# A change to a kernel

A Trainium2 kernel in raw Bass. Each change is traced through the code before it is run; then its result is given, and at the end why.

## The inputs

The reference program's inputs, by name, type and shape:

~~~text
x: float32 [50000, 96]
src: int32 [50000]
dst: int32 [50000]
edge_attr_32: float32 [50000, 32]
L0_gnn_W: float32 [96, 96]
L0_gnn_b: float32 [96]
L1_gnn_W1_msg: float32 [96, 96]
L1_gnn_W1_edge: float32 [32, 96]
L1_gnn_W1_root: float32 [96, 96]
L1_gnn_b1: float32 [96]
L1_gnn_W2_msg: float32 [96, 96]
L1_gnn_W2_edge: float32 [32, 96]
L1_gnn_W2_root: float32 [96, 96]
L1_gnn_b2: float32 [96]
L2_gnn_W: float32 [96, 96]
L2_gnn_b: float32 [96]
L3_gnn_W: float32 [96, 96]
L3_gnn_att_src: float32 [96]
L3_gnn_att_dst: float32 [96]
L3_gnn_bias: float32 [96]
~~~

## The kernel

This version passes the check below. Parts that the changes do not touch are left out, as marked.

~~~python
import numpy as np
import concourse.bass as bass
from concourse import mybir
from contextlib import ExitStack
F32 = mybir.dt.float32
I32 = mybir.dt.int32
F16 = mybir.dt.float16
ALU = mybir.AluOpType
ACT = mybir.ActivationFunctionType
D = 96
DE = 32
Q = 8
# ... lines 13 to 16 left out
K = 391
# ... lines 18 to 20 left out
NCH = (K + Q - 1) // Q
FIX = K
TR = EP + 128
YW = D + 2
COUNT, ROW = D, D + 1
BITS = 9
BIG = 1.0e38
FAR = 1 << 20
WHOLE = 1.5 * (1 << 23)
LN_EPS = 1e-5
MSG_EPS = 1e-7
# ... lines 32 to 37 stand in the diff
class Stage(ExitStack):
    def __init__(self, nc):
        super().__init__()
        self.nc, self.sems = nc, []
    def sem(self, name):
        self.sems.append(self.enter_context(self.nc.semaphore(name)))
        return self.sems[-1]
def tiles(c):
    return min(Q, K - c * Q) if c < NCH else 1
def cols(c):
    first = c * Q if c < NCH else FIX
    return slice(first, first + tiles(c))
def rows(table, c):
# ... lines 51 to 58 stand in the diff
    return slice(STARTS[c], STARTS[c + 1])
def part_of(table, c):
    if c < NL:
        return table[0:EP, :].rearrange("(p k) d -> p k d", p=128)[:, span(c), :]
    return table[EP:TR, :].rearrange("(p k) d -> p k d", k=1)
def sums_of(hist, c):
    return hist.rearrange("(p k) d -> p k d", p=128)[:, span(c), :]
# ... lines 66 to 94 stand in the diff
                                     ALU.mult, ALU.add)
            dve.drain()
def rounds(n, s, of):
    return (n - s + of - 1) // of
def clear(sp, sems):
    numbers = sorted(s.num for s in sems)
    firsts = [n for n in numbers if n - 1 not in numbers]
    lasts = [n for n in numbers if n + 1 not in numbers]
    for first, last in zip(firsts, lasts):
# ... lines 104 to 135 left out
def segment_kernel(nc, x, src_k, dst_ext, dst_before, starts, edge_k, W0, b0, W1m, W1e, W1r, b1, W2m, W2e, W2r, b2,
                   Wg, bg, Wa, att, ba, out):
    ctx = ExitStack()
    with ctx:
        def sb(name, shape, dt=F32):
            return ctx.enter_context(nc.sbuf_tensor(name, shape, dt))
        def sem(name):
            return ctx.enter_context(nc.semaphore(name))
# ... lines 144 to 153 left out
        k.sem = sem
        first, second, third, fourth, fifth = (ctx.enter_context(Stage(nc)) for _ in range(5))
        k.ident = sb("ident", [128, 128])
        k.before = sb("before", [128, 128])
# ... lines 158 to 173 left out
        k.through = sb("through", [D, 128])
# ... lines 175 to 186 left out
        layer1(nc, k, third, second, "a", t1, r1, h1, edge_k, W1e, (t2, r2), (W2m, W2r, b2))
        second.close()
        layer1(nc, k, fourth, third, "b", t2, r2, h1b, edge_k, W2e, (t3,), None)
# ... lines 190 to 194 left out
def numbering(nc, k, stage, src_k, dst_ext, x, xraw):
    EXACT = 3
    ctx = ExitStack()
    with ctx:
        def sb(name, shape, dt=F32):
            return ctx.enter_context(nc.sbuf_tensor("nu_" + name, shape, dt))
        def ps(name):
            return ctx.enter_context(nc.psum_tensor("nu_" + name, [128, 512], F32))
        def sem(name):
            return stage.sem("nu_" + name)
# ... lines 205 to 209 left out
        lasts = sb("lasts", [128, K])
# ... lines 211 to 251 left out
        block = ctx.enter_context(nc.Block())
        flat = lambda at: dst_ext[at:at + EP].rearrange("(p j) -> p j", p=128)
        @block.sync
        def _(sp):
# ... lines 256 to 269 left out
        def _(pool):
# ... lines 271 to 301 left out
        def _(dve):
# ... lines 303 to 313 left out
            dve.tensor_tensor(lasts[:, :], upto[:, :], last[:, :], ALU.subtract)
# ... lines 315 to 318 left out
            dve.scalar_tensor_tensor(g[:, :], k.dstf[:, :], offs[:, 0:1], lasts[:, :],
# ... lines 320 to 329 left out
            def amounts():
                dve.memset(g[:, :], 0.0)
                dve.tensor_tensor(fp[:, :], k.pid_k[:, :], offs[:, :], ALU.subtract)
                dve.tensor_tensor(t[:, :], k.next_same[:, :], lasts[:, :], ALU.mult)
# ... lines 334 to 337 left out
            def compress(b):
                step, a, z = 1 << b, amount[:, b % 2, :], amount[:, (b + 1) % 2, :]
# ... lines 340 to 345 left out
                dve.tensor_tensor(z[:, 0:K - step], z[:, 0:K - step], moving[:, step:K], ALU.bitwise_or)
# ... lines 347 to 374 left out
            for b in reversed(range(BITS)):
                step = 1 << b
                dve.copy_predicated(E[:, step:K][:, ::-1], moved[:, b, step:K][:, ::-1], E[:, 0:K - step][:, ::-1])
# ... lines 378 to 383 left out
        def _(act):
# ... lines 385 to 394 left out
        def _(pe):
# ... lines 396 to 410 left out
def entry(nc, k, stage, x, dst_before, starts, xs):
# ... lines 412 to 420 left out
    with ctx:
        def sb(name, shape, dt=F32):
            return ctx.enter_context(nc.sbuf_tensor("en_" + name, shape, dt))
        def ps(name, banks=1):
            return ctx.enter_context(nc.psum_tensor("en_" + name, [128, banks * 512], F32))
        def sem(name):
            return stage.sem("en_" + name)
# ... lines 428 to 440 left out
        after = sb("after", [128, 128])
# ... lines 442 to 454 left out
        width = 2 * HOT * KP
# ... lines 456 to 492 left out
        block = ctx.enter_context(nc.Block())
        @block.sync
        def _(sp):
# ... lines 496 to 514 left out
        def _(pool):
# ... lines 516 to 531 left out
        def _(dve):
# ... lines 533 to 599 left out
            def write_table(i, values):
                dve.tensor_copy(ti[:, 0:K], values)
# ... lines 602 to 605 left out
                dve.tensor_tensor(table[:, i, 0, 0:K], values, low_bits[:, :], ALU.subtract).then_inc(tabled, 1)
# ... lines 607 to 663 left out
        def _(act):
# ... lines 665 to 693 left out
        def _(pe):
# ... lines 695 to 722 left out
            for i in range(2 * TILES):
                if i % TILES == 0:
                    pe.wait_ge(tabled, i // TILES + 1)
                if i >= 2:
                    pe.wait_ge(looked, i - 1)
                tile = i % TILES
                for part in range(2):
                    done = pe.matmul(psL[i % 2][:, 0:KP], turned_hi[:, tile * 128:(tile + 1) * 128],
                                     table[:, i // TILES, part, :], start=part == 0, stop=part == 1)
# ... lines 732 to 738 stand in the diff
            return ctx.enter_context(nc.sbuf_tensor("l0_" + name, shape, dt))
        def ps(name, banks):
            return ctx.enter_context(nc.psum_tensor("l0_" + name, [128, banks * 512], F32))
        def sem(name):
            return stage.sem("l0_" + name)
        w0 = sb("w0", [D, D])
        b0r = sb("b0r", [128, D])
        no_head = sb("no_head", [128, 1])
        w = sb("w", [D + 1, 2 * D])
# ... lines 748 to 753 left out
        shift = sb("shift", [128, 2, Q])
        sT = sb("sT", [D, 2, Q * 128])
        xT = sb("xT", [D + 1, 2, Q * 128])
        tr_out = sb("tr_out", [128, 2, Q, 2 * D])
        psS, psX, psN, psP = ps("psS", 1), ps("psX", 1), ps("psN", 2), ps("psP", 4)
        N = psN[:, :].rearrange("p (q d) -> p q d", q=Q)
        P = psP[:, :].rearrange("p (b d) -> p b d", b=4)
        sums = psN[:, 512:512 + ROW]
        weights = sem("weights")
# ... lines 763 to 769 stand in the diff
        linked = sem("linked")
        carried = sem("carried")
        counted = sem("counted")
        turned_s = sem("turned_s")
        copied_s = sem("copied_s")
        mixed = sem("mixed")
        joined = sem("joined")
        measured = sem("measured")
        rooted = sem("rooted")
# ... lines 779 to 786 left out
        parts = lambda c: [range(a, min(a + HALF, width(c))) for a in range(0, width(c), HALF)]
        LAST = NL + 2
        block = ctx.enter_context(nc.Block())
        @block.sync
        def _(sp):
            clear(sp, old.sems)
            sp.dma_start(w0[:, :], W0).then_inc(weights, 16)
            sp.dma_start(w[0:D, 0:D], Wm).then_inc(weights, 16)
            sp.dma_start(w[0:D, D:2 * D], Wr).then_inc(weights, 16)
            sp.dma_start(w[D:D + 1, D:2 * D], b).then_inc(weights, 16)
            sp.dma_start(b0r[:, :], b0.to_broadcast([128, D])).then_inc(weights, 16)
            raw_rows = xraw.rearrange("(p c q) d -> p c q d", p=128, q=Q)
            def load_raw(c):
                s = c % SLOTS
                if c >= SLOTS:
# ... lines 802 to 817 stand in the diff
                    sp.wait_ge(taken, c + 1)
                    sp.dma_start(part_of(t1, c), tr_out[:, u, 0:n, 0:D]).then_inc(stored[u], 16)
                    sp.dma_start(part_of(r1, c), tr_out[:, u, 0:n, D:2 * D]).then_inc(stored[u], 16)
            for u in range(2):
                sp.wait_ge(stored[u], 32 * rounds(NL + 1, u, 2))
        @block.gpsimd
        def _(pool):
            for c in range(LATE, NCH + 1):
                for q in range(tiles(c)):
                    at = cols(c).start + q
                    pool.indirect_dma_start(k.O[:, at, :], None, x,
# ... lines 829 to 847 stand in the diff
        def _(dve):
            dve.memset(w[D:D + 1, 0:D], 0.0)
            dve.memset(xT[D:D + 1, :, :], 1.0).then_inc(ready, 1)
            dve.wait_ge(weights, 80)
            def chain(c):
                S = tile(c)
                if c < RAW:
                    dve.wait_ge(raw_in[c % SLOTS], 16 * (c // SLOTS + 1))
                    dve.memset(S[:, :, COUNT:YW], 1.0)
                    dve.tensor_tensor(S[:, :, 0:D], S[:, :, 0:D],
                                      k.raw_factor[:, span(c)].unsqueeze(2).to_broadcast([128, Q, D]), ALU.mult)
                else:
                    dve.wait_ge(gathered.of(c), gathered.by(c))
                    dve.tensor_copy(k.src[:, span(c)], S[:, :, ROW])
                dve.drain()
                for q in range(width(c)):
                    at = STARTS[c] + q
                    if at:
# ... lines 866 to 870 left out
                        done.then_inc(linked if q < width(c) - 1 else chained, 1)
            def close():
# ... lines 873 to 875 left out
                dve.tensor_tensor(F[:, 0, 0:ROW], F[:, 0, 0:ROW], sums, ALU.add).then_inc(chained, 1)
            def join(c):
                u, n, v = c % 2, width(c), inv[:, c % 4, 0:width(c)]
                block = STARTS[c] // Q if c < NL else NCH
                if c == NL or STARTS[c] % Q == 0:
# ... lines 881 to 889 left out
                dve.wait_ge(counted, c + 1)
# ... lines 891 to 896 left out
                for q in range(n):
                    at = STARTS[c] + q
                    last = dve.scalar_tensor_tensor(k.O[:, at, :], N[:, q, 0:D], inv[:, c % 4, q:q + 1],
                                                    k.O[:, at, :], ALU.mult, ALU.add)
                last.then_inc(joined, 1)
                dve.drain()
                norm_stats(dve, lambda q: k.O[:, STARTS[c] + q, :], n, st, mv, u, measured)
            def factors(c):
                u, n = c % 2, width(c)
                dve.wait_ge(rooted, c + 1)
                dve.reciprocal(rstd[:, u, 0:n], rstd[:, u, 0:n])
# ... lines 908 to 922 stand in the diff
            dve.drain()
            dve.tensor_tensor(k.nidx[:, FIX:FIX + 1], no_head[:, :], k.nidx[:, FIX:FIX + 1], ALU.add)
        @block.scalar
        def _(act):
            def count(c):
                act.wait_ge(chained, c + 1)
                if c >= 4:
                    act.wait_ge(joined, c - 3)
                act.activation(inv[:, c % 4, 0:width(c)], tile(c)[:, :, COUNT], ACT.Sqrt).then_inc(counted, 1)
# ... lines 932 to 935 left out
            def apply(c):
                act.wait_ge(factored, c + 1)
                own = lambda q: k.O[:, STARTS[c] + q, :]
                norm_apply(act, own, own, rstd, shift, c % 2, width(c)).then_inc(normed, 1)
            def copy(c, i, psum, to, turned, multiplied, copied):
                part = parts(c)[i]
                lanes = slice(part[0] * 128, (part[-1] + 1) * 128)
                act.wait_ge(turned, fours(c) + i + 1)
# ... lines 944 to 960 left out
            for t in range(LAST + 1):
                for i in range(2):
                    if t >= 2 and i < len(parts(t - 2)):
                        copy(t - 2, i, psX, xT, turned_x, multiplied, copied_x)
                    if t < NL + 1 and i < len(parts(t)):
                        copy(t, i, psS, sT, turned_s, mixed, copied_s)
                if t < NL + 1:
                    count(t)
# ... lines 969 to 974 left out
        def _(pe):
            pe.wait_ge(ready, 1)
            pe.wait_ge(weights, 80)
            def turn_half(c, i, psum, tile_of, copied, turned):
                part = parts(c)[i]
                if c + i:
                    pe.wait_ge(copied, fours(c) + i)
                turn(pe, psum, lambda q: tile_of(part[q]), len(part), k.ident).then_inc(turned, 1)
            def turn_s(c, i):
                pe.wait_ge(chained, c + 1)
                turn_half(c, i, psS, lambda q: tile(c)[:, q, 0:D], copied_s, turned_s)
            def turn_x(c, i):
                pe.wait_ge(normed, c + 1)
                turn_half(c, i, psX, lambda q: k.O[:, STARTS[c] + q, :], copied_x, turned_x)
            def mix(c):
                pe.wait_ge(copied_s, fours(c + 1))
                if c >= 1:
                    pe.wait_ge(joined, c)
                for q in range(width(c)):
                    last = pe.matmul(N[:, q, 0:D], sT[:, c % 2, q * 128:(q + 1) * 128], w0[:, :], start=True, stop=True)
                last.then_inc(mixed, 1)
            def multiply(c):
                pe.wait_ge(copied_x, fours(c + 1))
                if c >= 1:
                    pe.wait_ge(taken, c)
                for q in range(width(c)):
                    last = pe.matmul(P[:, q // 2, q % 2 * 2 * D:(q % 2 + 1) * 2 * D],
# ... lines 1002 to 1008 stand in the diff
                for i in range(2):
                    if t >= 2 and i < len(parts(t - 2)):
                        turn_x(t - 2, i)
                    if t < NL + 1 and i < len(parts(t)):
                        turn_s(t, i)
                if t >= 2:
                    multiply(t - 2)
                if t < NL + 1:
                    mix(t)
def layer1(nc, k, stage, old, name, table, root_rows, hist, edge_k, We, to, node):
    first = name == "a"
    SLOTS = 4
    HELD = 3
    PACK = Q // 2
    ctx = ExitStack()
    with ctx:
        def sb(tag, shape, dt=F32):
            return ctx.enter_context(nc.sbuf_tensor(f"l1{name}_{tag}", shape, dt))
        def ps(tag, banks):
            return ctx.enter_context(nc.psum_tensor(f"l1{name}_{tag}", [128, banks * 512], F32))
        def sem(tag):
            return stage.sem(f"l1{name}_{tag}")
# ... lines 1031 to 1034 left out
        edge = sb("edge", [PACK * DE, 2, 128])
# ... lines 1036 to 1046 left out
            mv = sb("mv", [128, 2, Q, 2])
            lg = sb("lg", [128, 2, Q])
            rstd = sb("rstd", [128, 2, Q])
            shift = sb("shift", [128, 2, Q])
            m, leaked = (ps(tag, 2)[:, :].rearrange("p (q d) -> p q d", q=Q)[:, :, 0:D] for tag in ("psM", "psL"))
            t_out = sb("t_out", [128, 2, Q, 2 * D])
        WAYS = 1 if first else 2
        psE = [ps(f"psE{u}", 2) for u in range(WAYS)]
        E = [half[:, :].rearrange("p (q d) -> p q d", q=Q) for half in psE]
        weights = sem("weights")
# ... lines 1057 to 1063 stand in the diff
        edged = sem("edged")
        if first:
            added = sem("added")
        chained = sem("chained")
        linked = sem("linked")
        ends_turned = sem("ends_turned")
        ends_chained = sem("ends_chained")
        carried = sem("carried")
        joined = sem("joined")
        stored = [sem(f"stored{u}") for u in range(2)]
# ... lines 1074 to 1080 left out
        V = lambda c: E[STARTS[c] // Q % WAYS][:, STARTS[c] % Q:STARTS[c] % Q + width(c), 0:D]
        LAST = NL + 1
        block = ctx.enter_context(nc.Block())
        @block.sync
        def _(sp):
            clear(sp, old.sems)
            sp.wait_ge(blank, 1)
            for i in range(PACK):
                sp.dma_start(we[i * DE:(i + 1) * DE, i * D:(i + 1) * D], We).then_inc(weights, 16)
            if first:
                Wm, Wr, b = node
                sp.dma_start(w[0:D, 0:D], Wm).then_inc(weights, 16)
# ... lines 1093 to 1102 stand in the diff
            def store(c):
                u, n = c % 2, width(c)
                if first:
                    sp.wait_ge(taken_t, c + 1)
                    sp.dma_start(part_of(to[0], c), t_out[:, u, 0:n, :]).then_inc(stored[u], 16)
                    sp.wait_ge(taken_r, c + 1)
                    sp.dma_start(part_of(to[1], c), r_out[:, u, 0:n, :]).then_inc(stored[u], 16)
                else:
                    sp.wait_ge(weighted, c + 1)
# ... lines 1112 to 1127 stand in the diff
            for u in range(2):
                sp.wait_ge(stored[u], (32 if first else 16) * rounds(NL + 1, u, 2))
# ... lines 1130 to 1147 stand in the diff
        def _(dve):
            dve.memset(we[:, :], 0.0).then_inc(blank, 1)
            if first:
                dve.memset(w[D:D + 1, 0:D], 0.0)
                dve.memset(xT[D:D + 1, :], 1.0)
            dve.memset(chain_out[:, 0:1], 0.0).then_inc(ready, 1)
            def chain(c):
                S = tile(c)
# ... lines 1156 to 1162 stand in the diff
                else:
                    if c == 0:
                        dve.tensor_copy(S[:, 0, :], by[:, 0, :])
                    dve.drain()
                for q in range(width(c)):
                    at = STARTS[c] + q
                    if at:
                        if q and at > 1:
                            dve.wait_ge(linked, links(c, q - 1))
# ... lines 1172 to 1174 left out
                        done.then_inc(linked if q < width(c) - 1 else chained, 1)
# ... lines 1176 to 1187 left out
            def join(c):
# ... lines 1189 to 1192 left out
                if c < NL:
                    for q in range(n):
                        at = STARTS[c] + q
# ... lines 1196 to 1200 left out
                if first:
                    for q in range(n):
                        last = dve.scalar_tensor_tensor(r[:, q, :], r[:, q, :], LEAK, r[:, q, :], ALU.mult, ALU.max)
                    last.then_inc(joined, 1)
                else:
                    dve.scalar_tensor_tensor(leaked[:, 0:n, :], r, LEAK, r, ALU.mult, ALU.max).then_inc(joined, 1)
                    dve.drain()
                    dve.tensor_tensor(k.O[:, span(c), :], k.O[:, span(c), :], leaked[:, 0:n, :], ALU.add)
                    dve.drain()
                    norm_stats(dve, lambda q: k.O[:, STARTS[c] + q, :], n, st, mv, c % 2, measured)
            def factors(c):
                dve.wait_ge(rooted, c + 1)
                norm_shift(dve, mv, rstd, shift, c % 2, width(c), factored)
            def weigh(c):
                u, n = c % 2, width(c)
                dve.wait_ge(exped, c + 1)
# ... lines 1217 to 1226 stand in the diff
                if not first and t >= NL:
                    weigh(t - 1)
                if t == NL:
# ... lines 1230 to 1237 stand in the diff
        @block.scalar
        def _(act):
            if not first:
                act.preload_act_table_set("natural_log_exp_and_others")
            act.wait_ge(ready, 1)
            def copy(c):
                act.wait_ge(turned, c + 1)
                if c >= 1:
                    act.wait_ge(multiplied, c)
# ... lines 1247 to 1260 left out
            def apply(c):
                u, n = c % 2, width(c)
                act.wait_ge(factored, c + 1)
                own = lambda q: k.O[:, STARTS[c] + q, :]
# ... lines 1265 to 1275 left out
                    if t >= 1:
                        take(t - 1)
                    if t < NL + 1:
                        copy(t)
                elif t >= 1:
                    root(t - 1)
                    apply(t - 1)
        @block.tensor
        def _(pe):
# ... lines 1285 to 1296 stand in the diff
                    if not first:
                        pe.matmul(V(c)[:, a:a + n, :], k.ident[:, :], tile(c)[:, a:a + n, :], start=True, stop=False,
                                  skip_group_check=True)
                    pe.wait_ge(edge_in[at // 4], 16 * (STARTS[c] // Q + 1))
                    mine = we[:, at % PACK * D:(at % PACK + n) * D].rearrange("p (q d) -> p q d", q=n)
                    pe.matmul(V(c)[:, a:a + n, :], edge[:, at // PACK, :], mine,
                              start=first, stop=True, skip_group_check=not first).then_inc(edged, 1)
            def close():
                pe.wait_ge(chained, NL)
# ... lines 1306 to 1308 left out
            def turn_rows(c):
                pe.wait_ge(joined, c + 1)
# ... lines 1311 to 1321 left out
            for t in range(LAST + 1):
                if first and t >= 1:
                    multiply(t - 1)
                for c in entering(t + 1):
# ... lines 1326 to 1330 left out
def layer2(nc, k, stage, old, table, hist, t4, Wg, bg, Wa, att, ba):
    SLOTS = 3
    W2 = 2 * D
    ctx = ExitStack()
    with ctx:
        def sb(name, shape, dt=F32):
            return ctx.enter_context(nc.sbuf_tensor("l2_" + name, shape, dt))
        def ps(name, banks):
            return ctx.enter_context(nc.psum_tensor("l2_" + name, [128, banks * 512], F32))
        def sem(name):
            return stage.sem("l2_" + name)
# ... lines 1342 to 1359 left out
        W4 = D + 2
        PACK = 5
        P0 = psP[:, 0:PACK * W4].rearrange("p (q d) -> p q d", q=PACK)
        P1 = psP[:, 512:512 + (Q - PACK) * W4].rearrange("p (q d) -> p q d", q=Q - PACK)
        sums = psT[:, 512:512 + W2]
        def parts(n):
            return [(0, min(n, PACK), P0)] + ([(PACK, n, P1)] if n > PACK else [])
        weights = sem("weights")
        ready = sem("ready")
# ... lines 1369 to 1375 stand in the diff
        carried = sem("carried")
        copied = sem("copied")
        inverted = sem("inverted")
        joined = sem("joined")
        turned_v = sem("turned_v")
        copied_v = sem("copied_v")
        mixed = sem("mixed")
        added = sem("added")
        measured = sem("measured")
# ... lines 1385 to 1395 left out
        LAST = NL + LATE + 5
        block = ctx.enter_context(nc.Block())
        @block.sync
        def _(sp):
            clear(sp, old.sems)
            sp.dma_start(wg[0:D, :], Wg).then_inc(weights, 16)
            sp.dma_start(wg[D:D + 1, :], bg).then_inc(weights, 16)
            sp.dma_start(w4[0:D, 0:D], Wa).then_inc(weights, 16)
            sp.dma_start(att_in[:, :], att).then_inc(weights, 16)
# ... lines 1405 to 1413 stand in the diff
                    sp.dma_start(part_of(t4, c), t_out[:, u, 0:n, :]).then_inc(stored[u], 16)
            for u in range(2):
                sp.wait_ge(stored[u], 16 * rounds(NL + 1, u, 2))
# ... lines 1417 to 1434 stand in the diff
        def _(dve):
            dve.memset(w4[D:D + 1, :], 0.0).then_inc(ready, 1)
            dve.memset(vT[D:D + 1, :], 1.0)
            dve.memset(xT[D:D + 1, :], 1.0).then_inc(ready, 1)
            dve.wait_ge(set_up, 1)
            dve.tensor_copy(waT[:, :], psT[0:D, 0:D]).then_inc(widened, 1)
            dve.wait_ge(set_up, 2)
            dve.tensor_copy(w4[0:D, D:D + 2], psX[0:D, 0:2]).then_inc(widened, 1)
            def chain(c):
                S = tile(c)
                dve.wait_ge(gathered.of(c), gathered.by(c))
                dve.drain()
                for q in range(width(c)):
                    at = STARTS[c] + q
                    if at:
# ... lines 1450 to 1454 left out
                        done.then_inc(linked if q < width(c) - 1 else chained, 1)
            def close():
# ... lines 1457 to 1460 left out
                dve.tensor_tensor(F[:, 0, :], F[:, 0, :], carry[:, :], ALU.add).then_inc(chained, 1)
# ... lines 1462 to 1465 left out
            def join(c):
# ... lines 1467 to 1469 left out
                if c < NL:
                    for q in range(n):
                        at = STARTS[c] + q
# ... lines 1473 to 1476 left out
                last.then_inc(joined, 1)
            def measure(c):
                u, n = c % 2, width(c)
                dve.wait_ge(mixed, c + 1)
                dve.tensor_tensor(k.O[:, span(c), :], k.O[:, span(c), :], N[:, 0:n, 0:D], ALU.add).then_inc(added, 1)
                dve.drain()
                norm_stats(dve, lambda q: k.O[:, STARTS[c] + q, :], n, st, mv, u, measured)
# ... lines 1484 to 1489 left out
            for t in range(LAST + 1):
# ... lines 1491 to 1494 left out
                for c in entering(t):
# ... lines 1496 to 1505 left out
        def _(act):
            def invert(c):
                u, n = c % 2, width(c)
                v = inv[:, u, 0:n, :]
                act.wait_ge(chained, c + 1)
# ... lines 1511 to 1526 left out
            def apply(c):
                act.wait_ge(factored, c + 1)
                own = lambda q: k.O[:, STARTS[c] + q, :]
# ... lines 1530 to 1560 left out
        def _(pe):
# ... lines 1562 to 1567 left out
            def turn_v(c):
                pe.wait_ge(joined, c + 1)
# ... lines 1570 to 1572 left out
            def mix(c):
                pe.wait_ge(copied_v, c + 1)
                if c >= 1:
                    pe.wait_ge(added, c)
# ... lines 1577 to 1579 left out
            def turn_x(c):
# ... lines 1581 to 1583 left out
                turn(pe, psX, lambda q: k.O[:, STARTS[c] + q, :], width(c), k.ident).then_inc(turned_x, 1)
            def multiply(c):
                pe.wait_ge(copied_x, c + 1)
                if c >= 1:
                    pe.wait_ge(taken, c)
                for a, z, P in parts(width(c)):
                    for q in range(a, z):
                        last = pe.matmul(P[:, q - a, :], xT[:, q * 128:(q + 1) * 128], w4[:, :],
                                         start=True, stop=True)
                last.then_inc(multiplied, 1)
            for t in range(LAST + 1):
                for c in due(t - 4, LATE):
# ... lines 1596 to 1602 stand in the diff
                for c in due(t - 3, LATE):
                    turn_x(c)
                for c in due(t - 1, LATE):
                    mix(c)
def layer3(nc, k, stage, t4, hist, out):
    SLOTS = 4
    W3 = D + 1
    SCORE, TOP = D, D + 1
    ctx = ExitStack()
    with ctx:
        def sb(name, shape, dt=F32):
            return ctx.enter_context(nc.sbuf_tensor("l3_" + name, shape, dt))
        def ps(name):
            return ctx.enter_context(nc.psum_tensor("l3_" + name, [128, 512], F32))
        def sem(name):
            return stage.sem("l3_" + name)
# ... lines 1619 to 1638 left out
        e_out = sb("e_out", [128, 3, Q, D])
        st = sb("st", [128, Q, 6])
        mv = sb("mv", [128, 2, Q, 2])
        rstd = sb("rstd", [128, 2, Q])
        shift = sb("shift", [128, 2, Q])
        psR, psX, psF, psK = ps("psR"), ps("psX"), ps("psF"), ps("psK")
        ex = psK[:, 0:2 * 4 * Q].rearrange("p (u i q) -> p u i q", u=2, i=4)
        share = psK[:, 2 * 4 * Q:2 * 6 * Q].rearrange("p (u i q) -> p u i q", u=2, i=2)
        psY = ctx.enter_context(nc.psum_tensor("l3_psY", [128, 1024], F32))
# ... lines 1648 to 1654 stand in the diff
        started = sem("started")
        scored = sem("scored")
        exped = sem("exped")
        chained = sem("chained")
        linked = sem("linked")
        diagonal = sem("diagonal")
        spread_top = sem("spread_top")
        maxed = sem("maxed")
        weighted = sem("weighted")
# ... lines 1664 to 1668 left out
        joined = sem("joined")
# ... lines 1670 to 1675 left out
        scattered = [k.sem(f"l3_scattered{u}") for u in range(2)]
        tile = lambda c: place(G, c) if c < NL else F[:, :, :]
        LAST = NL + 1
        block = ctx.enter_context(nc.Block())
        @block.sync
        def _(sp):
            for t in range(NL + 2):
                if t < NL + 1:
                    if t >= 2:
# ... lines 1685 to 1709 stand in the diff
                u = c % 2
                pool.wait_ge(normed, c + 1)
                for q in range(width(c)):
                    at = STARTS[c] + q
                    pool.indirect_dma_start(out, bass.IndirectOffsetOnAxis(k.nidx[:, at:at + 1], 0),
# ... lines 1715 to 1723 stand in the diff
            for u in range(2):
                pool.wait_ge(scattered[u], 16 * sum(width(c) for c in range(u, NL + 1, 2)))
        @block.vector
        def _(dve):
            dve.memset(ones[:, :], 1.0)
            dve.memset(top[:, 0:1], 0.0)
            dve.tensor_tensor(fixed[:, :], k.own[:, FIX, 1:2], k.has_dead[:, :], ALU.mult).then_inc(fixed_ready, 1)
            dve.tensor_tensor(own_score[:, :], k.own[:, :, 0], k.own[:, :, 1], ALU.add)
            dve.tensor_tensor(to_score[:, :], k.own[:, 0:K, 1], k.lastok[:, :], ALU.mult)
# ... lines 1733 to 1743 left out
            def score(c):
                u, at, n = c % 2, STARTS[c], width(c)
# ... lines 1746 to 1749 left out
                dve.wait_ge(gathered.of(c), gathered.by(c))
# ... lines 1751 to 1771 left out
            def chain(c):
# ... lines 1773 to 1779 left out
                for q in range(width(c)):
                    if c or q:
                        if c and not q:
                            dve.wait_ge(chained, c)
                        elif STARTS[c] + q > 1:
# ... lines 1785 to 1788 left out
                        done.then_inc(linked if q < width(c) - 1 else chained, 1)
# ... lines 1790 to 1807 left out
            def close():
# ... lines 1809 to 1812 left out
                dve.scalar_tensor_tensor(F[:, 0, 0:W3], F[:, 0, 0:W3], diag[:, 0:1], psF[:, 0:W3],
                                         ALU.mult, ALU.add).then_inc(chained, 1)
                dve.drain()
            def weigh(c):
                u, n = c % 2, width(c)
                dve.wait_ge(exped, c + 1)
                dve.wait_ge(chained, c + 1)
# ... lines 1820 to 1828 left out
            def join(c):
# ... lines 1830 to 1839 left out
                dve.tensor_tensor(mine, neighbours[:, 0:n, :], mine, ALU.add).then_inc(joined, 1)
# ... lines 1841 to 1868 left out
        def _(act):
# ... lines 1870 to 1883 left out
            def tanh(c):
                u, n = c % 2, width(c)
                act.wait_ge(joined, c + 1)
# ... lines 1887 to 1893 left out
            def apply(c):
                u, n = c % 2, width(c)
                act.wait_ge(factored, c + 1)
                norm_apply(act, lambda q: e_out[:, c % 3, q, :], lambda q: k.O[:, STARTS[c] + q, :], rstd, shift, u, n)\
# ... lines 1898 to 1909 left out
        def _(pe):
# ... lines 1911 to 1917 left out
            pe.wait_ge(chained, NL)
            pe.matmul(psF[:, 0:W3], XT[:, :], tile(NL - 1)[:, width(NL - 1) - 1, 0:W3], start=True, stop=True)\
              .then_inc(carried, 1)
def kernel(**inputs):
# ... lines 1922 to 1944 left out
    args = [put("x_pad", x), put("src_k", src.reshape(128, K)), put("dst_ext", dst_ext),
            put("dst_before", dst_ext[0:EP:K].reshape(128, 1)), put("starts", starts), put("edge_k", by_tile(attr))]
# ... lines 1947 to 1952 left out
~~~

## The check

Each version is built for the chip and then run in the instruction-level simulator with its race detector on. The run must end, and the outputs must be finite and agree with the reference within bounds. A version can fail by a data race, a semaphore race, a deadlock, NaN or inf, wrong values, a read of memory that it has not written, or a refusal by the build. The simulator fills memory that was never written with NaN and refuses most reads of bytes that still belong to an earlier tile.

## Change 1, to the kernel above

~~~diff
--- before.py
+++ after.py
@@ -32,6 +32,8 @@
 LEAK = 0.01
 LEAK_ATT = 0.2
 LATE_COL = (NCH - 1) * Q
+HALF = Q // 2
+SPLIT = 4
 assert N_NODES == N_EDGES and (NCH - 1) * Q < K <= NCH * Q and K < 1 << BITS
 class Kept:
     pass
@@ -51,8 +53,11 @@
     if c < NCH:
         return table[0:EP, :].rearrange("(p k) d -> p k d", p=128)[:, cols(c), :]
     return table[EP:TR, :].rearrange("(p k) d -> p k d", k=1)
-STARTS = [b * Q for b in range(NCH - 1)] + [NCH * Q - 8, NCH * Q - 4, NCH * Q - 2, K, K + 1]
+STARTS = [b * Q for b in range(NCH - 1 - SPLIT)]
+STARTS += [b * Q + h for b in range(NCH - 1 - SPLIT, NCH - 1) for h in (0, HALF)]
+STARTS += [NCH * Q - 8, NCH * Q - 4, NCH * Q - 2, K, K + 1]
 NL = len(STARTS) - 2
+TAIL = NL - 2
 def width(c):
     return STARTS[c + 1] - STARTS[c]
 def span(c):
@@ -66,29 +71,44 @@
 def place(G, c):
     slot, first = STARTS[c] // Q % G.shape[1], STARTS[c] % Q
     return G[:, slot, first:first + width(c), :]
+def place_of(c, slots):
+    return STARTS[c] // Q % slots, STARTS[c] % Q // HALF
+def holder(tile):
+    return max(c for c in range(NL) if STARTS[c] <= tile)
 def fours(c):
     return sum((width(i) + 3) // 4 for i in range(c))
+class Places:
+    def __init__(self, sem, name, slots):
+        self.slots = slots
+        self.sems = {(s, h): sem(f"{name}{s}_{h}") for s in range(slots) for h in range(2)}
+    def of(self, c):
+        return self.sems[place_of(c, self.slots)]
+    def among(self, c, first=0):
+        return [i for i in range(first, c + 1) if place_of(i, self.slots) == place_of(c, self.slots)]
+    def stores(self, c):
+        return 16 * len(self.among(c))
+    def last_stores(self):
+        lasts = {place_of(c, self.slots): c for c in range(TAIL - 1)}
+        return [(self.of(c), self.stores(c)) for c in lasts.values()]
 class Landed:
     def __init__(self, k, name, slots, first=0):
         self.first = first
-        self.slots = [k.sem(f"{name}_gathered{s}") for s in range(slots)]
-        self.late = [k.sem(f"{name}_late{c}") for c in range(NCH, NL)]
+        self.places = Places(k.sem, f"{name}_gathered", slots)
+        self.late = [k.sem(f"{name}_late{c}") for c in range(TAIL, NL)]
     def of(self, c):
-        return self.slots[c % len(self.slots)] if c < NCH else self.late[c - NCH]
+        return self.places.of(c) if c < TAIL else self.late[c - TAIL]
     def by(self, c):
-        return 16 * ((c - self.first) // len(self.slots) * Q + width(c)) if c < NCH else 16 * width(c)
+        return 16 * sum(width(i) for i in self.places.among(c, self.first)) if c < TAIL else 16 * width(c)
 def entering(step):
-    return range(NCH - 1, NL) if step == NCH - 1 else range(step, min(step + 1, NCH - 1))
+    return range(TAIL - 1, NL) if step == TAIL - 1 else range(step, min(step + 1, TAIL - 1))
 def due(step, late):
     return [step] if 0 <= step < NL else [NL] if step == NL + late else []
 def links(c, q):
     return STARTS[c] + q - c
-def kept_before(s, slots):
-    return sum(c % slots == s for c in range(NCH - 1))
 def select_head(dve, k, F, tile, w):
     dve.tensor_scalar(F[:, 0, 0:w], F[:, 0, 0:w], k.head_early[:, 0:1], None, ALU.mult)
     dve.drain()
-    for c in range(NCH - 1, NL):
+    for c in range(TAIL - 1, NL):
         for q in range(width(c)):
             at = STARTS[c] + q
             dve.scalar_tensor_tensor(F[:, 0, 0:w], tile(c)[:, q, 0:w], k.dead[:, at:at + 1], F[:, 0, 0:w],
@@ -732,7 +752,6 @@
                 done.then_inc(spread, 1)
 def layer0(nc, k, stage, old, x, xraw, xs, hist, t1, r1, W0, b0, Wm, Wr, b):
     SLOTS = 4
-    HALF = Q // 2
     ctx = ExitStack()
     with ctx:
         def sb(name, shape, dt=F32):
@@ -763,7 +782,7 @@
         gathered = Landed(k, "l0", SLOTS, RAW)
         raw_in = [sem(f"raw_in{s}") for s in range(SLOTS)]
         placed = [k.sem(f"l0_placed{c}") for c in range(LATE, NCH + 1)]
-        kept = [sem(f"kept{s}") for s in range(SLOTS)]
+        kept = Places(sem, "kept", SLOTS)
         headed = k.sem("l0_headed")
         ready = sem("ready")
         chained = sem("chained")
@@ -802,16 +821,16 @@
                     sp.wait_ge(turned_s, fours(c - SLOTS + 1))
                     sp.wait_ge(counted, c - SLOTS + 1)
                     sp.wait_ge(chained, c - SLOTS + 2)
-                    sp.wait_ge(kept[s], 16 * (c // SLOTS))
+                    sp.wait_ge(kept.of(c - SLOTS), kept.stores(c - SLOTS))
                 sp.dma_start(tile(c)[:, :, 0:D], raw_rows[:, c, :, :]).then_inc(raw_in[s], 16)
             for c in range(SLOTS):
                 load_raw(c)
             for t in range(LAST + 1):
                 if t >= 2 and t + 2 < RAW:
                     load_raw(t + 2)
-                if t < NCH - 1:
+                if t < TAIL - 1:
                     sp.wait_ge(chained, t + 1)
-                    sp.dma_start(sums_of(hist, t), tile(t)).then_inc(kept[t % SLOTS], 16)
+                    sp.dma_start(sums_of(hist, t), tile(t)).then_inc(kept.of(t), 16)
                 c = t - 2
                 if c >= 0:
                     u, n = c % 2, width(c)
@@ -829,19 +848,19 @@
                                             bass.IndirectOffsetOnAxis(k.nidx[:, at:at + 1], 0))\
                         .then_inc(placed[c - LATE], 16)
             for c in range(RAW, NL):
-                s = c % SLOTS
-                if SLOTS <= c < NCH:
-                    pool.wait_ge(turned_s, fours(c - SLOTS + 1))
-                    pool.wait_ge(counted, c - SLOTS + 1)
-                    pool.wait_ge(chained, c - SLOTS + 2)
-                    pool.wait_ge(kept[s], 16 * (c // SLOTS))
+                if STARTS[c] >= SLOTS * Q:
+                    held = holder(STARTS[c] - SLOTS * Q)
+                    pool.wait_ge(turned_s, fours(held + 1))
+                    pool.wait_ge(counted, held + 1)
+                    pool.wait_ge(chained, held + 2)
+                    pool.wait_ge(kept.of(held), kept.stores(held))
                 for q in range(width(c)):
                     at = STARTS[c] + q
                     pool.indirect_dma_start(tile(c)[:, q, :], None, xs,
                                             bass.IndirectOffsetOnAxis(k.src[:, at:at + 1], 0))\
                         .then_inc(gathered.of(c), 16)
-            for s in range(SLOTS):
-                pool.wait_ge(kept[s], 16 * kept_before(s, SLOTS))
+            for stored_sums, count in kept.last_stores():
+                pool.wait_ge(stored_sums, count)
             pool.indirect_dma_start(F[:, 0, :], None, hist, bass.IndirectOffsetOnAxis(k.hrow[:, 0:1], 0))\
                 .then_inc(headed, 16)
         @block.vector
@@ -908,15 +927,15 @@
                 dve.drain()
                 norm_shift(dve, mv, rstd, shift, u, n, factored)
             for t in range(LAST + 1):
-                if t < NCH:
+                if t < TAIL:
                     chain(t)
                 if 1 <= t < NL + 2:
                     join(t - 1)
                     factors(t - 1)
-                if t == NCH - 1:
-                    for c in range(NCH, NL):
+                if t == TAIL - 1:
+                    for c in range(TAIL, NL):
                         chain(c)
-                if t == NCH:
+                if t == TAIL:
                     close()
             dve.tensor_scalar(no_head[:, :], k.has_dead[:, :], -float(FAR), float(FAR), ALU.mult, ALU.add)
             dve.scalar_tensor_tensor(k.nidx[:, 0:K], k.dead[:, :], float(FAR), k.nidx[:, 0:K], ALU.mult, ALU.add)
@@ -1002,7 +1021,7 @@
                                      xT[:, c % 2, q * 128:(q + 1) * 128], w[:, :], start=True, stop=True)
                 last.then_inc(multiplied, 1)
             for t in range(LAST + 1):
-                if t == NCH:
+                if t == TAIL:
                     pe.wait_ge(chained, NL)
                     pe.matmul(sums, k.carry_from[:, :], tile(NL - 1)[:, width(NL - 1) - 1, 0:ROW],
                               start=True, stop=True).then_inc(carried, 1)
@@ -1057,7 +1076,7 @@
         blank = sem("blank")
         ready = sem("ready")
         gathered = Landed(k, f"l1{name}", SLOTS)
-        kept = [sem(f"kept{s}") for s in range(SLOTS)]
+        kept = Places(sem, "kept", SLOTS)
         edge_in = [sem(f"edge_in{u}") for u in range(2)]
         rows_in = [sem(f"rows_in{s}") for s in range(HELD)]
         headed = k.sem(f"l1{name}_headed")
@@ -1093,10 +1112,11 @@
                 sp.dma_start(w[0:D, D:2 * D], Wr).then_inc(weights, 16)
                 sp.dma_start(w[D:D + 1, D:2 * D], b).then_inc(weights, 16)
             def load(c):
-                for h in range(2) if c < NCH else []:
-                    if c >= 1:
-                        sp.wait_ge(edged, 2 * (c - 1) + h + 1)
-                    sp.dma_start(edge[:, h, :], edge_k[c, h]).then_inc(edge_in[h], 16)
+                block, half = divmod(STARTS[c], Q)
+                for h in (half // HALF,) if TAIL - 1 > c >= NCH - 1 - SPLIT else range(2) if c < TAIL else ():
+                    if block >= 1:
+                        sp.wait_ge(edged, 2 * (block - 1) + h + 1)
+                    sp.dma_start(edge[:, h, :], edge_k[block, h]).then_inc(edge_in[h], 16)
                 if c >= HELD:
                     sp.wait_ge(turned if first else joined, c - HELD + 1)
                 sp.dma_start(R[:, c % HELD, 0:width(c), :], part_of(root_rows, c)).then_inc(rows_in[c % HELD], 16)
@@ -1112,16 +1132,16 @@
                     sp.dma_start(part_of(to[0], c), t_out[:, u, 0:n, :]).then_inc(stored[u], 16)
             def keep(h):
                 sp.wait_ge(chained, h + 1)
-                sp.dma_start(sums_of(hist, h), tile(h)).then_inc(kept[STARTS[h] // Q % SLOTS], 16)
+                sp.dma_start(sums_of(hist, h), tile(h)).then_inc(kept.of(h), 16)
             load(0)
             for t in range(LAST + 1):
-                if t < NCH:
+                if t < TAIL:
                     load(t + 1)
-                if t < NCH - 1:
+                if t < TAIL - 1:
                     keep(t)
-                if t == NCH - 1:
+                if t == TAIL - 1:
                     load(NL - 1)
-                if t == NCH:
+                if t == TAIL:
                     load(NL)
                 if t >= 1:
                     store(t - 1)
@@ -1130,18 +1150,18 @@
         @block.gpsimd
         def _(pool):
             for c in range(NL):
-                s = c % SLOTS
-                if SLOTS <= c < NCH:
-                    pool.wait_ge(joined, c - SLOTS + 1)
-                    pool.wait_ge(chained, c - SLOTS + 2)
-                    pool.wait_ge(kept[s], 16 * (c // SLOTS))
+                if STARTS[c] >= SLOTS * Q:
+                    held = holder(STARTS[c] - SLOTS * Q)
+                    pool.wait_ge(joined, held + 1)
+                    pool.wait_ge(chained, held + 2)
+                    pool.wait_ge(kept.of(held), kept.stores(held))
                 for q in range(width(c)):
                     at = STARTS[c] + q
                     pool.indirect_dma_start(tile(c)[:, q, :], None, table,
                                             bass.IndirectOffsetOnAxis(k.src[:, at:at + 1], 0))\
                         .then_inc(gathered.of(c), 16)
-            for s in range(SLOTS):
-                pool.wait_ge(kept[s], 16 * kept_before(s, SLOTS))
+            for stored_sums, count in kept.last_stores():
+                pool.wait_ge(stored_sums, count)
             pool.indirect_dma_start(F[:, 0, :], None, hist, bass.IndirectOffsetOnAxis(k.hrow[:, 0:1], 0))\
                 .then_inc(headed, 16)
         @block.vector
@@ -1156,7 +1176,7 @@
                 by = S if first else V(c)
                 if first:
                     dve.wait_ge(gathered.of(c), gathered.by(c))
-                dve.wait_ge(edged, fours(c + 1 if c < NCH else NL))
+                dve.wait_ge(edged, fours(c + 1 if c < TAIL else NL))
                 if first:
                     dve.tensor_tensor(S, S, V(c), ALU.add).then_inc(added, 1)
                     dve.drain()
@@ -1217,10 +1237,10 @@
                 dve.scalar_tensor_tensor(t_out[:, u, 0:n, D:2 * D], m[:, 0:n, :], MSG_EPS, t_out[:, u, 0:n, 0:D],
                                          ALU.add, ALU.mult).then_inc(weighted, 1)
             for t in range(LAST + 1):
-                if t < NCH:
+                if t < TAIL:
                     chain(t)
-                if not first and t == NCH - 1:
-                    for c in range(NCH, NL):
+                if not first and t == TAIL - 1:
+                    for c in range(TAIL, NL):
                         chain(c)
                 if not first and t >= 1:
                     factors(t - 1)
@@ -1230,8 +1250,8 @@
                     close()
                 if t < NL + 1:
                     join(t)
-                if first and t == NCH - 1:
-                    for c in range(NCH, NL):
+                if first and t == TAIL - 1:
+                    for c in range(TAIL, NL):
                         chain(c)
                 if not first and 1 <= t < NL:
                     weigh(t - 1)
@@ -1285,12 +1305,9 @@
             pe.wait_ge(weights, 16 * PACK + 48 if first else 16 * PACK)
             pe.wait_ge(ready, 1)
             def edges(c):
-                if first:
-                    if 1 <= c < NCH:
-                        pe.wait_ge(added, c)
-                else:
-                    if WAYS <= c < NCH:
-                        pe.wait_ge(chained, c - WAYS + 1)
+                if WAYS * Q <= STARTS[c] < NCH * Q - HALF:
+                    pe.wait_ge(added if first else chained, holder(STARTS[c] - WAYS * Q) + 1)
+                if not first:
                     pe.wait_ge(gathered.of(c), gathered.by(c))
                 for a in range(0, width(c), 4):
                     n, at = min(4, width(c) - a), STARTS[c] % Q + a
@@ -1369,7 +1386,7 @@
         set_up = sem("set_up")
         widened = sem("widened")
         gathered = Landed(k, "l2", SLOTS)
-        kept = [sem(f"kept{s}") for s in range(SLOTS)]
+        kept = Places(sem, "kept", SLOTS)
         headed = k.sem("l2_headed")
         chained = sem("chained")
         linked = sem("linked")
@@ -1405,9 +1422,9 @@
             sp.wait_ge(ready, 1)
             sp.dma_start(w4[D:D + 1, 0:D], ba).then_inc(weights, 16)
             for t in range(LAST + 1):
-                if t < NCH - 1:
+                if t < TAIL - 1:
                     sp.wait_ge(chained, t + 1)
-                    sp.dma_start(sums_of(hist, t), tile(t)).then_inc(kept[t % SLOTS], 16)
+                    sp.dma_start(sums_of(hist, t), tile(t)).then_inc(kept.of(t), 16)
                 for c in due(t - 4, LATE):
                     u, n = c % 2, width(c)
                     sp.wait_ge(taken, c + 1)
@@ -1417,18 +1434,18 @@
         @block.gpsimd
         def _(pool):
             for c in range(NL):
-                s = c % SLOTS
-                if SLOTS <= c < NCH:
-                    pool.wait_ge(joined, c - SLOTS + 1)
-                    pool.wait_ge(chained, c - SLOTS + 2)
-                    pool.wait_ge(kept[s], 16 * (c // SLOTS))
+                if STARTS[c] >= SLOTS * Q:
+                    held = holder(STARTS[c] - SLOTS * Q)
+                    pool.wait_ge(joined, held + 1)
+                    pool.wait_ge(chained, held + 2)
+                    pool.wait_ge(kept.of(held), kept.stores(held))
                 for q in range(width(c)):
                     at = STARTS[c] + q
                     pool.indirect_dma_start(tile(c)[:, q, :], None, table,
                                             bass.IndirectOffsetOnAxis(k.src[:, at:at + 1], 0))\
                         .then_inc(gathered.of(c), 16)
-            for s in range(SLOTS):
-                pool.wait_ge(kept[s], 16 * kept_before(s, SLOTS))
+            for stored_sums, count in kept.last_stores():
+                pool.wait_ge(stored_sums, count)
             pool.indirect_dma_start(F[:, 0, :], None, hist, bass.IndirectOffsetOnAxis(k.hrow[:, 0:1], 0))\
                 .then_inc(headed, 16)
         @block.vector
@@ -1596,7 +1613,7 @@
                     multiply(c)
                 for c in due(t - 1, LATE):
                     turn_v(c)
-                if t == NCH:
+                if t == TAIL:
                     pe.wait_ge(chained, NL)
                     pe.matmul(sums, k.carry_from[:, :], tile(NL - 1)[:, width(NL - 1) - 1, :], start=True, stop=True)\
                       .then_inc(carried, 1)
@@ -1648,7 +1665,7 @@
         psB = ctx.enter_context(nc.psum_tensor("l3_psB", [128, 1024], F32))
         tanhs, neighbours = (half[:, :].rearrange("p (q d) -> p q d", q=Q)[:, :, 0:D] for half in (psY, psB))
         gathered = Landed(k, "l3", SLOTS)
-        kept = [sem(f"kept{s}") for s in range(SLOTS)]
+        kept = Places(sem, "kept", SLOTS)
         rows_in = [sem(f"rows_in{u}") for u in range(2)]
         headed = k.sem("l3_headed")
         fixed_ready = sem("fixed_ready")
@@ -1685,25 +1702,25 @@
                         sp.wait_ge(mixed, t - 1)
                     sp.dma_start(H[:, t % 2, 0:width(t), :], part_of(t4, t)).then_inc(rows_in[t % 2], 16)
                 c = t - 1
-                if 0 <= c < NCH - 1:
+                if 0 <= c < TAIL - 1:
                     sp.wait_ge(chained, c + 1)
-                    sp.dma_start(sums_of(hist, c), tile(c)).then_inc(kept[STARTS[c] // Q % SLOTS], 16)
+                    sp.dma_start(sums_of(hist, c), tile(c)).then_inc(kept.of(c), 16)
         @block.gpsimd
         def _(pool):
             def gather(c):
-                s = c % SLOTS
-                if SLOTS <= c < NCH:
-                    pool.wait_ge(joined, c - SLOTS + 1)
-                    pool.wait_ge(chained, c - SLOTS + 2)
-                    pool.wait_ge(kept[s], 16 * (c // SLOTS))
+                if STARTS[c] >= SLOTS * Q:
+                    held = holder(STARTS[c] - SLOTS * Q)
+                    pool.wait_ge(joined, held + 1)
+                    pool.wait_ge(chained, held + 2)
+                    pool.wait_ge(kept.of(held), kept.stores(held))
                 for q in range(width(c)):
                     at = STARTS[c] + q
                     pool.indirect_dma_start(tile(c)[:, q, :], None, t4,
                                             bass.IndirectOffsetOnAxis(k.src[:, at:at + 1], 0))\
                         .then_inc(gathered.of(c), 16)
             def head():
-                for s in range(SLOTS):
-                    pool.wait_ge(kept[s], 16 * kept_before(s, SLOTS))
+                for stored_sums, count in kept.last_stores():
+                    pool.wait_ge(stored_sums, count)
                 pool.indirect_dma_start(F[:, 0, :], None, hist, bass.IndirectOffsetOnAxis(k.hrow[:, 0:1], 0))\
                     .then_inc(headed, 16)
             def scatter(c):
@@ -1715,9 +1732,9 @@
                                             k.O[:, at, :], None, bounds_check=NP - 1,
                                             oob_is_err=False).then_inc(scattered[u], 16)
             for t in range(NL + 3):
-                for c in range(NCH - 1, NL) if t == NCH - 1 else range(t, min(t + 1, NCH - 1)):
+                for c in entering(t):
                     gather(c)
-                if t == NCH:
+                if t == TAIL:
                     head()
                 if t >= 2:
                     scatter(t - 2)
~~~

### Trace

1. Hunks in order.
- Adds globals `HALF = 4`, `SPLIT = 4`.
- `STARTS` splits four blocks into halves; adds `TAIL`.
- Adds `place_of`, `holder`, `Places` (2·slots semaphores); `Landed` uses them; `entering` and `select_head` move from `NCH` to `TAIL`; `kept_before` goes.
- layer0: local `HALF` goes; `kept` becomes `Places`; SP keep and raw waits, Pool waits through `holder`, DVE and PE schedule on `TAIL`.
- layer1: `kept`; `load` picks edge halves; SP, Pool and DVE schedule on `TAIL`; the PE `edges` wait is rewritten.
- layer2, layer3: `kept`, Pool waits, `TAIL` schedule; layer3 gathers through `entering`.

2. Numbers. NCH = 49. Old STARTS: 0..376, 384, 388, 390, 391, 392; NL = 51, so old NCH = NL − 2. New: c 0..43 start 0..344; c 44..51 start 352, 356, …, 380; c52 = 384 (width 4), c53 = 388 (2), c54 = 390 (1), c55 = 391. That is 57 entries, NL = 55, TAIL = 53. The role of TAIL matches old NCH. `fours(44)` = 88, `fours(52)` = 96, `fours(53)` = 97, `fours(55)` = 99, the old total.

3. Semaphore count. Do they fit? `Landed` grows by slots: 4+4+4+3+4 = 19 on `k.sem`, alive for the kernel. `kept` grows by 4 per stage, with about two or three stages open. The Trainium skill, "Trainium Kernel Development and Optimization", gives 256 per core. The base total cannot be formed from the printed lines; growth is about 30.

4. `gathered`. With 4 slots, c44 has place (0,0), c45 (0,1), c52 (0,0), c53 and c54 use `late`. `by(52)` is 16 times the summed widths of the chunks at (0,0) from `first` through 52 itself. Can later increments meet a wait early? gather(52) waits `chained >= held + 2` with held = holder(352) = 44, so chain(44) has passed its wait. Full blocks all use (s,0). Sound. `kept` is the same: keep(52) does not exist (`t < TAIL - 1`), and keep(44) follows chain(44), whose gather waited `kept.stores(40)`.

5. Pool slot reuse. c44: held = holder(320) = 40; c45: holder(324) = 40; c52: 44; c53: holder(356) = 45; c54: holder(358) = 45. `chained >= held + 2` covers the next chunk's read of the last tile. `last_stores` covers chunks 0..51 at eight places. layer2 with 3 slots: c50 (376) held = holder(352) = 44; c53 (388): holder(364) = 47; c54: 47. Does DVE reach join(47) before chain(53)? chain(53) enters at step 52, far later. layer3 Pool: gather(53) at t = 52 needs `joined >= 46`; scatter(t−2) earlier on Pool needs only earlier chunks. No cycle.

6. layer0 raw part. `load_raw` waits `kept.of(c - SLOTS)`, `stores` = 16·(number of chunks ≤ c−4 in that slot) = 16·(c // 4) for full blocks, as before. RAW, LATE and the lines 881 to 889 are left out; `join` forms `block = STARTS[c] // Q`, which follows the split.

7. layer1 edge loads. load(c), c ≤ 43: both halves. c44: half 0 of block 44, waits `edged >= 87`; the 87th increment is block 43 half 0, the last reader. c45: half 1, `edged >= 88`. c52: `TAIL - 1 > c` fails, `range(2)`, waits 95 and 96 (chunks 50, 51). c53: none. `edge_in[h]` gets one load per block, matching `16 * (STARTS[c] // Q + 1)`. SP order: load(t+1) precedes keep(t); load(45) at t = 44 needs edges(43) done, true. load(52) at t = 51 needs edges(51), which needs load(51), already issued. load(53) at t = 52 waits `turned >= 51`, load(54) `turned >= 52`; as in the old tail shift.

8. PE `edges` wait, first layer (WAYS = 1). c44: holder(344)+1 = 44; c45: holder(348)+1 = 44; c46: holder(352)+1 = 45; c47: 46; c52: holder(376)+1 = 51; c53: 388 < 388 fails, no wait. psE has two banks, `E` viewed with q = 8 gives 128 columns each, so q 0..3 lie in bank 0 and q 4..7 in bank 1. Halves use separate banks: edges(45) writes bank 1 while chain(44) reads bank 0. edges(46) writes bank 0 after `added >= 45`, chain(44). Closed for c ≤ 52.

9. Edges(53) and (54) in the first layer. They write bank 1, last read by `dve.tensor_tensor(S, S, V(c), ALU.add)` in chain(51), increment 52 of `added`. In the old code edges(48) waited `added >= 48`, covering both banks of block 47. Now edges(52) waits only `added >= 51`, chain(50). What orders edges(53) after chain(51)? The PE loop runs `multiply(t - 1)`, then `for c in entering(t + 1)`. Chunks 52, 53, 54 enter at t + 1 = 52, so t = 51. Before them PE runs multiply(50) and turn_rows(50), which waits `joined >= 51`. DVE order: step 50 chain(50), join(50); step 51 chain(51), join(51). So `joined >= 51` precedes chain(51). multiply(50) depends on ACT copy(50), which waits `turned` 51; lines 1311 to 1321 are left out, but take(49) is the natural other wait and carries nothing of chain(51). `edge_in[1]` for block 48: SP issued it after `edged >= 96` and after keep(50), `chained >= 51`, chain(50) only. keep(51) comes after load(52). store(49) waits on ACT. No printed path runs from chain(51)'s add to edges(53). PE writes V(53), columns q 4..5 of bank 1, while DVE may read V(51), the same bytes.

10. Does the position of turn_rows change this? Lines 1326 to 1330 are left out. If turn_rows(t) came after edges in the step, step 50 gives turn_rows(50), as assumed; turn_rows(51) comes in step 51, after the `entering(52)` loop that opens lines 1325–1326. The write precedes it. The gap stands. The Trainium skill, "PSUM — Partial Sum Buffer", states that a TensorE write with a VectorE read in one bank collides without arbitration.

11. Second layer (WAYS = 2). c53 writes E[0] bank 1, last used by block 46 half 1, c49, needing `chained >= 50`. edges(52) waits holder(368)+1 = 49 only. But PE waits `gathered.of(53)`; the gather waited `chained >= 47` only, and `edge_in` load(52) followed keep(50), `chained >= 51`. That covers chain(49). Closed, provided DMA completion carries the issue-side wait.

12. The upper bound `NCH * Q - HALF` = 388 excludes exactly c53 and c54, which confirms step 9. chain(52) waits `edged >= 97`, chain(53) `fours(NL)` = 99, so the reads after the write are ordered; only the write against chain(51)'s earlier read is open. chain(51) waits `gathered` and `edged >= 96`, so it can easily lag behind PE, whose edges(53) itself waits only for the edge DMA.

13. Weighing. Counts, slots and edge loads agree; no deadlock is found. The semaphore total is a possible build refusal but cannot be shown. The unordered PSUM access in layer1 "a", edges(53) against the add in chain(51), rests on printed lines and holds on every schedule as a missing order. The forecast is a data race on psE bank 1.

Verdict before the run: it fails with a data race (chance of passing: 12 in 100).

### Result

The version failed with a data race.

~~~text
PsumBankConflict: PSUM bank conflict (core 0): PE WRITE(l1a_psE0) and the earlier DVE READ(l1a_psE0) both use PSUM bank 7, partitions 0-31, and nothing orders them: the earlier instruction is DVE instruction #4369 and engine PE is only synchronized with DVE instructions through #4368.
Prior Instruction I-19186 : DVE TensorTensor wait:S[l1a_edged]>=96 out=[dt.float32@l1a_G_set+2688:[[3072, 128], [1, 384]]] in=[dt.float32@l1a_G_set+2688:[[3072, 128], [1, 384]], dt.float32@l1a_psE0_set+512:[[1024, 128], [128, 4], [1, 96]]] op=AluOpType.add  update:S[l1a_added]++1
Current Instruction I-20886 :  PE Matmult wait:S[l1a_edge_in1]>=784 out=[dt.float32@l1a_psE0_set+512:[[1024, 128], [128, 2], [1, 96]]] in=[dt.float32@l1a_we_set:[[384, 128], [1, 192]], dt.float32@l1a_edge_set+128:[[256, 128], [1, 128]]] start_tensor_calc=True stop_tensor_calc=True tile_size=(128, 128) tile_position=(0, 0)  update:S[l1a_edged]++1
~~~

## Trying a fix

Step 9 found it: G offset 2688 is slot 3, tile 4, so DVE #4369 is `chain(51)`'s add. The PE write at +512, waiting for `l1a_edge_in1` at 784 = 16 * 49, is `edges(53)`. The bound `< NCH * Q - HALF` excludes it; a repair can wait for `added` 52.

~~~diff
--- before.py
+++ after.py
@@ -1306,5 +1306,5 @@
             pe.wait_ge(ready, 1)
             def edges(c):
-                if WAYS * Q <= STARTS[c] < NCH * Q - HALF:
+                if STARTS[c] >= WAYS * Q:
                     pe.wait_ge(added if first else chained, holder(STARTS[c] - WAYS * Q) + 1)
                 if not first:
~~~

For chunks 53 and 54 the first layer now waits for `holder(380) + 1` and `holder(382) + 1`, both 52, which `chain(51)` gives. That chain needs `edged` 96, from `edges(51)`, already issued, so no cycle shows. The second layer waits for `chained` 50, equally early. No semaphore or space is added. The remaining risk is a later fault in layer1, layer2 or layer3 that this race hid, some of it in left-out lines. Chance of passing: 77 in 100.

The patched version passed the check.

The run confirms that the wait for `added` 52 closes the race and brings no deadlock; the patched version was not run on a chip. The patch cures the fault, giving up only the unsafe overlap of edges(53) with the add of chain(51). Chunk 54's wait repeats chunk 53's, and in the second layer `chained >= 50` makes direct an order that step 11 found indirectly. No run tested that layer's wait alone. No other printed place needs the same mend.

## Why change 1 failed

The rule, from the message and the Trainium skill, "PSUM — Partial Sum Buffer": two engines that use one bank and quadrant need a semaphore order, and a wait on a chunk earlier than the one that last read that bank does not give it. Before the change, edges(48) waited `added >= 48`, which covered the read of both banks by the whole block 47. The chunks at 388 and 390 came later in PE's queue and needed no wait of their own.

A chip would be harmed when the two overlap (not run): the page reports a collision error and wrong reads, and the matmul can overwrite edge terms that chain(51) has not yet read.

The trace in hindsight. Steps 8, 9 and 12 decided it. One count in step 3 is false: `kept` grows by 3, not 4, in layer2, where `SLOTS` is 3; this does not bear on the result.

Steps 9 and 10 rested on left-out lines for `multiply` and `turn_rows`, so the words of step 13 that the finding "rests on printed lines" are too strong; the message confirms the gap. Step 6 left `RAW`, `LATE` and part of `join` unseen; the patched version keeps those lines and passes. The semaphore doubt of step 3 is settled, since the kernel built. Step 11's indirect order for the second layer stays untested: the failing run stopped at layer1 "a", and the patched guard adds a direct wait there.

To carry over. When chunks are split so that one wait no longer covers both PSUM banks of a block, work out for every chunk, the tail chunks above all, which instruction of another engine last used the bank and quadrants it writes. Then test the bounds of the wait's guard at those chunks' exact start values.
